# A change to a kernel

A Trainium2 kernel in raw Bass. Each change is traced through the code before it is run; then its result is given, and at the end why.

## The inputs

From the reference program:

~~~python
kernel_name = 'mk_adaln_d1_jaxref_r4_50fd78'
~~~

The reference program's inputs, by name, type and shape:

~~~text
L0_attn_x: float32 [8, 1024, 256]
L0_attn_W_q: float32 [256, 256]
L0_attn_W_k: float32 [256, 256]
L0_attn_W_v: float32 [256, 256]
L0_attn_W_o: float32 [256, 256]
L0_attn_W_down_kv: float32 [256, 64]
L0_attn_W_up_k: float32 [64, 256]
L0_attn_W_up_v: float32 [64, 256]
L0_ffn_w_gate: float32 [704, 256]
L0_ffn_w_up: float32 [704, 256]
L0_ffn_w_down: float32 [256, 704]
L0_c: float32 [8, 256]
L0_wmod: float32 [256, 1536]
~~~

## The kernel

This version passes the check below. Parts that the changes do not touch are left out, as marked.

~~~python
from contextlib import ExitStack
import concourse.bass as bass
from concourse import mybir
F32 = mybir.dt.float32
BF16 = mybir.dt.bfloat16
U32 = mybir.dt.uint32
ALU = mybir.AluOpType
ACT = mybir.ActivationFunctionType
AX = mybir.AxisListType
P = 128
B, S, D = 8, 1024, 256
H, HD, DL = 16, 16, 64
# ... lines 13 to 16 left out
TILES = S // P
HALF = 512
UH = 4
UNITS = H // UH
TERMS = 6
KROWS = TERMS * HD
# ... lines 23 to 26 left out
ROWS = KROWS + 3
TOEPLITZ = 2 * S - P
QUANT_STEPS = 10
# ... lines 30 to 37 left out
def setup_stage(nc, ctx, t, keep):
    st = ctx.enter_context(ExitStack())
    def sb(name, shape, dt):
        return st.enter_context(nc.sbuf_tensor(name, shape, dt))
    def sem(name):
        return st.enter_context(nc.semaphore(name))
# ... lines 44 to 50 left out
    mod_ps = st.enter_context(nc.psum_tensor("mod_ps", [P, HALF], F32))
    turn_ps = st.enter_context(nc.psum_tensor("turn_ps", [P, HALF], F32))
    down_ps = st.enter_context(nc.psum_tensor("down_ps", [P, HALF], F32))
# ... lines 54 to 57 left out
    block = st.enter_context(nc.Block())
    @block.sync
    def _(sp):
# ... lines 61 to 69 left out
        sp.dma_start(keep["ident"][:], t["ident"]).then_inc(weights_in, 16)
        sp.dma_start(wmod_lo[:], t["wmod"][:, 0:2 * D].rearrange("(k p) n -> p k n", p=P)).then_inc(weights_in, 16)
    @block.scalar
# ... lines 73 to 75 left out
    @block.tensor
    def _(pe):
# ... lines 78 to 85 left out
        for r in range(DC):
            for k in range(DC):
                mm = pe.transpose(turn_ps[:, (k * DC + r) * P:(k * DC + r + 1) * P],
                                  wkv[:, r, k * P:(k + 1) * P], keep["ident"][:])
# ... lines 90 to 96 left out
    @block.vector
    def _(dve):
# ... lines 99 to 110 left out
        nc.vector.tensor_scalar(keep["wq_s"][:], keep["wq"][:], float(D) ** -0.5, None, ALU.mult).then_inc(setup_done, 1)
        dve.wait_ge(setup_done, 4)
    st.close()
def project_stage(nc, ctx, t, keep):
    st = ctx.enter_context(ExitStack())
    TH = HALF // P
    BLOCKS = 8
    RING = 8
    def sb(name, shape, dt):
        return st.enter_context(nc.sbuf_tensor(name, shape, dt))
    def sem(name):
        return st.enter_context(nc.semaphore(name))
# ... lines 123 to 132 left out
    full = sb("full", [P, RING, HALF], F32)
    rest = sb("rest", [P, RING, HALF], F32)
    parts = sb("parts", [P, RING, 3, HALF], BF16)
    v_out = [sb(f"v_out{i}", [P, TH, H, VW], F32) for i in range(2)]
    xt_ps = st.enter_context(nc.psum_tensor("xt_ps", [P, DC, HALF], F32))
    q_ps = st.enter_context(nc.psum_tensor("q_ps", [P, DC, HALF], F32))
    lat_ps = st.enter_context(nc.psum_tensor("lat_ps", [P, HALF], F32))
    v_ps = st.enter_context(nc.psum_tensor("v_ps", [P, HALF], F32))
    k_ps = st.enter_context(nc.psum_tensor("k_ps", [P, DC, HALF], F32))
# ... lines 142 to 151 left out
    parts_free = [sem(f"parts_free{i}") for i in range(RING)]
    v_free = [sem(f"v_free{i}") for i in range(2)]
    block = st.enter_context(nc.Block())
# ... lines 155 to 157 left out
    @block.sync
    def _(sp):
# ... lines 160 to 165 left out
        def store(b, hf):
            for n in range(BLOCKS):
# ... lines 168 to 170 left out
                sp.dma_start(t["splits"][b, 2 * tensor + version, :, chunk * P:(chunk + 1) * P,
                                         hf * HALF:(hf + 1) * HALF].rearrange("t p c -> p t c"),
                             parts[:, n % RING]).then_inc(parts_free[n % RING], 16)
            sp.wait_ge(v_copied, 2 * (2 * b + hf) + 2)
            for u in range(UNITS):
                sp.dma_start(t["v"][b, u, :, hf * TH:(hf + 1) * TH, :],
                             v_out[hf][:, :, u * UH:(u + 1) * UH, :].rearrange("p t h c -> p t (h c)")
# ... lines 178 to 187 left out
        for i in range(RING):
            sp.wait_ge(parts_free[i], 16 * (1 + BLOCKS // RING * 2))
# ... lines 190 to 194 left out
        for i in range(RING):
            sp.wait_ge(parts_free[i], 16 * (1 + BLOCKS // RING * 2 * B))
        for i in range(2):
            sp.wait_ge(v_free[i], 16 * UNITS * (1 + B))
    @block.vector
    def _(dve):
        dve.sem_inc(x_free, 2)
        dve.sem_inc(q_free, 1)
        dve.sem_inc(k_free, 1)
# ... lines 204 to 216 left out
        def normalise(b, hf):
            h = 2 * b + hf
            dve.wait_ge(rstd_ready, h + 1)
            for i in range(TH):
                op = nc.vector.tensor_scalar(xhat[hf][:, i, :], x_in[hf][:, i, :], mean_var[:, i, 0:1],
                                             rstd[:, i:i + 1], ALU.subtract, ALU.mult)
                op.then_inc(xhat_ready, 1)
            dve.wait_ge(xhat_ready, TH * (h + 1))
            dve.sem_inc(x_free, 1)
        def splits(b, hf):
            h = 2 * b + hf
            def scaled(n):
# ... lines 229 to 231 left out
                op = nc.vector.tensor_tensor(full[:, n % RING, :], source[:, chunk, :],
                                             rows[:, version ^ tensor, hf * HALF:(hf + 1) * HALF], ALU.mult)
                op.then_inc(full_ready, 1)
                if n % 4 == 3:
                    dve.wait_ge(full_ready, BLOCKS * h + n + 1)
                    dve.sem_inc((q_free, k_free)[tensor], 1)
            def without_high(n):
                dve.wait_ge(high_ready, BLOCKS * h + n + 1)
                nc.vector.tensor_tensor(rest[:, n % RING, :], full[:, n % RING, :], parts[:, n % RING, 0, :],
# ... lines 241 to 259 left out
    @block.gpsimd
    def _(pool):
# ... lines 262 to 271 left out
        def low_parts(b, hf):
            for n in range(BLOCKS):
# ... lines 274 to 276 left out
                nc.gpsimd.tensor_tensor(parts[:, n % RING, 2, :], rest[:, n % RING, :], parts[:, n % RING, 1, :],
# ... lines 278 to 287 left out
    @block.tensor
    def _(pe):
        def turn(b, hf):
            h = 2 * b + hf
            pe.wait_ge(xhat_ready, TH * (h + 1))
            for i in range(TH):
                for k in range(DC):
                    mm = pe.transpose(xt_ps[:, k, i * P:(i + 1) * P], xhat[hf][:, i, k * P:(k + 1) * P],
                                      keep["ident"][:])
# ... lines 297 to 312 left out
        def project_kv(b, hf):
# ... lines 314 to 319 left out
            for i in range(TH):
                at = (v_ps, lat_ps)[i // 2][:, i % 2 * D:(i % 2 + 1) * D]
                mm = pe.matmul(at, lat_t[hf][:, i * P:(i + 1) * P], keep["wup_v"][:], start=True, stop=True)
                if i % 2 == 1:
                    mm.then_inc(v_ready, 1)
        def steps(b):
            for hf in range(2):
                project_q(b, hf)
                latent(b, hf)
                if later(b, hf, 1):
                    turn(*later(b, hf, 1))
                project_kv(b, hf)
        turn(0, 0)
# ... lines 333 to 335 left out
    @block.scalar
    def _(act):
        for i in range(RING):
            act.sem_inc(parts_free[i], 16)
        for i in range(2):
            act.sem_inc(v_free[i], 16 * UNITS)
        act.sem_inc(lat_free, 1)
        act.wait_ge(v_preset, 5)
        n_mod = DC * B
        def modulate(b, hf):
            h = 2 * b + hf
            count = held(act, h + 1)
            for k in range(DC):
                at = held(act, k * B + b)
# ... lines 350 to 352 left out
                nc.scalar.activation(h_t[hf][:, k, :], xt_ps[:, k, :], ACT.Identity,
                                     bias=keep["mod_cols"][:, bass.ds(at, 1)],
                                     scale=keep["mod_cols"][:, bass.ds(n_mod + at, 1)]).then_inc(h_ready, 1)
        def copy_latent(b, hf):
            h = 2 * b + hf
            act.wait_ge(lat_ready, h + 1)
            nc.scalar.activation(lat_t[hf][:], lat_ps[0:DL, :], ACT.Copy).then_inc(lat_copied, 1)
        def copy_v(b, hf):
            h = 2 * b + hf
            act.wait_ge(v_free[hf], 16 * UNITS * (b + 1))
            for i, bank in enumerate((v_ps, lat_ps)):
                act.wait_ge(v_ready, 2 * h + i + 1)
                nc.scalar.activation(
                    v_out[hf][:, 2 * i:2 * i + 2, :, 0:HD],
                    bank[:].rearrange("p (t h c) -> p t h c", t=2, h=H), ACT.Copy).then_inc(v_copied, 1)
            act.wait_ge(v_copied, 2 * (h + 1))
            act.sem_inc(lat_free, 1)
        def high(b, hf, n):
            h = 2 * b + hf
            act.wait_ge(full_ready, BLOCKS * h + n + 1)
            act.wait_ge(parts_free[n % RING], 16 * (BLOCKS // RING * h + n // RING + 1))
            nc.scalar.activation(parts[:, n % RING, 0, :], full[:, n % RING, :], ACT.Copy).then_inc(high_ready, 1)
        def middle(b, hf, n):
            act.wait_ge(rest_ready, BLOCKS * (2 * b + hf) + n + 1)
            nc.scalar.activation(parts[:, n % RING, 1, :], rest[:, n % RING, :], ACT.Copy).then_inc(middle_ready, 1)
# ... lines 378 to 391 left out
        for b in range(0, B - 1):
            steps(b)
        steps(B - 1)
    st.close()
def load_stack(sp, t, dst, terms, b, u, version, loaded):
    for n, part in enumerate(terms):
        sp.dma_start(dst[n * HD:(n + 1) * HD],
                     t["splits"][b, version, part, u * UH * HD:(u + 1) * UH * HD, :].rearrange(
                         "(h d) s -> d h s", d=HD)).then_inc(loaded, 16)
def attend_stage(nc, ctx, t, w):
    st = ctx.enter_context(ExitStack())
    STEPS = 16
    MAX_TILES = UH * TILES
    PER_STEP = MAX_TILES // STEPS
    AHEAD = MAX_TILES // 2
    DIAG = 4
    SCORE_TILES = STEPS * UH
# ... lines 409 to 414 stand in the diff
    def sb(name, shape, dt):
        return st.enter_context(nc.sbuf_tensor(name, shape, dt))
    def sem(name):
        return st.enter_context(nc.semaphore(name))
    low = [[first[0:ROWS]] + [sb(f"{n}_low{i}", [ROWS, UH, S], BF16) for i in range(1, UNITS)]
           for n, first in zip("qk", w["first_low"])]
    up = [[sb(f"{n}_up{i}", [ROWS, UH, S], BF16) for i in range(2)] for n in "qk"]
    v = [sb(f"v{i}", [P, TILES, UH, VW], F32) for i in range(2)]
    probs = sb("probs", [P, PROBS, UH, HALF], F32)
    diag = sb("diag", [P, 2, UH, P], F32)
    shift = sb("shift", [P, 2, UH, HALF], F32)
    toeplitz = w["toeplitz"]
    diag_decay = sb("diag_decay", [P, P], F32)
    unread = sb("unread", [P, 2, S], BF16)
    row_max = sb("row_max", [P, 2, UH * TILES], F32)
    max_rest = sb("max_rest", [P, UH * TILES], F32)
    max_parts = sb("max_parts", [P, 3, UH * TILES], BF16)
    max_turned = sb("max_turned", [3 * UH * TILES, P], BF16)
    max_whole = sb("max_whole", [UH * TILES, P], F32)
    ident_bf = sb("ident_bf", [P, P], BF16)
    out_t = sb("out_t", [P, OUTS, HALF], F32)
# ... lines 436 to 446 stand in the diff
    const_loaded, minus_ones_set, ident_ready = sem("const_loaded"), sem("minus_ones_set"), sem("ident_ready")
    low_loaded = [w["first_low_loaded"]] + [sem(f"low_loaded{i}") for i in range(1, UNITS)]
    up_loaded = [sem(f"up_loaded{i}") for i in range(2)]
    v_loaded = [sem(f"v_loaded{i}") for i in range(2)]
# ... lines 451 to 467 stand in the diff
        return 2 * DIAG * unit + sum(is_diagonal(j) for j in range(g))
    def steps_back(b, u, g, n):
        return (b, u, g - n) if g >= n else (b if u > 0 else b - 1, (u - 1) % UNITS, g - n + STEPS)
    def steps_on(b, u, g):
        return (b, u, g + 1) if g < STEPS - 1 else (b if u < UNITS - 1 else b + 1, (u + 1) % UNITS, 0)
    def tiles_of(b, u, g, last):
        later = 1 if g < STEPS // 2 else 2
        if last and later == 1 or isinstance(b, int) and UNITS * b + u + later >= UNITS * B:
# ... lines 476 to 481 stand in the diff
        def load_low(b, u):
            load_stack(sp, t, low[0][u], Q_TERMS, b, u, Q_LOW, low_loaded[u])
            load_stack(sp, t, low[1][u], K_TERMS, b, u, K_LOW, low_loaded[u])
        def load_up(b, u):
            load_stack(sp, t, up[0][u % 2], Q_TERMS, b, u, Q_UP, up_loaded[u % 2])
            load_stack(sp, t, up[1][u % 2], K_TERMS, b, u, K_UP, up_loaded[u % 2])
        def load_v(b, u):
            sp.dma_start(v[u % 2][:].rearrange("p k h c -> p k (h c)"), t["v"][b, u]).then_inc(v_loaded[u % 2], 16)
        def load_max_rows(unit, u):
            sp.wait_ge(max_turn_copied, 2 * (unit + 1))
            n = UH * TILES
            for q in (low[0][u], up[0][u % 2]):
                for i in range(3):
                    sp.dma_start(q[KROWS + i:KROWS + i + 1].rearrange("o h (c q) -> o (h c) q", q=P),
                                 max_turned[i * n:(i + 1) * n, :]).then_inc(max_rows_loaded, 16)
            if unit > 0:
                sp.wait_ge(shift_loaded[1], 16 * unit)
            sp.dma_start(t["max_whole"], max_whole[:]).then_inc(max_stored, 16)
        def load_shift(unit, hf):
            sp.wait_ge(max_stored, 16 * (unit + 1))
            if unit > 0:
                sp.wait_ge(diag_shifted, 2 * DIAG * (unit - 1) + DIAG * (hf + 1))
            sp.dma_start(shift[:, hf], t["max_whole"].rearrange("(h c) q -> h (c q)", c=TILES)[
                :, hf * HALF:(hf + 1) * HALF].unsqueeze(0).broadcast_to([P, UH, HALF])).then_inc(shift_loaded[hf], 16)
        def store_out(unit, hf):
            b, u, n = unit // UNITS, unit % UNITS, 2 * unit + hf
            queries = slice(hf * HALF, (hf + 1) * HALF)
            sp.wait_ge(out_copied, n + 1)
            for h in range(UH):
                sp.dma_start(t["attn_t"][b, u * UH + h, :, queries],
                             out_t[h * VW:h * VW + HD, n % OUTS, :]).then_inc(out_stored[n % OUTS], 16)
            sp.dma_start(t["sums"][b, u * UH:(u + 1) * UH, queries],
                         out_t[HD:P:VW, n % OUTS, :]).then_inc(out_stored[n % OUTS], 16)
# ... lines 515 to 522 stand in the diff
                if unit > 0:
                    sp.wait_ge(pv_done, STEPS * unit)
                load_v((unit + 1) // UNITS, (unit + 1) % UNITS)
            if unit > 0:
                store_out(unit - 1, 1)
            store_out(unit, 0)
            if nonlast:
                load_max_rows(unit + 1, (unit + 1) % UNITS)
                load_shift(unit + 1, 0)
            if unit + 3 < UNITS * B:
                load_low((unit + 3) // UNITS, (unit + 3) % UNITS)
        load_up(0, 0)
        load_v(0, 0)
        load_low(0, 1)
        load_low(0, 2)
        load_max_rows(0, 0)
        load_shift(0, 0)
        load_shift(0, 1)
        for at, source in enumerate((2, 5, 3, 4)):
            sp.dma_start(w["wmod_hi"][:, :, at, :], t["wmod"][:, source * D:(source + 1) * D].rearrange(
                "(k p) n -> p k n", p=P)).then_inc(wmod_loaded, 16)
        full = FF // P
        for dst, src in ((w["wdn"][:], t["w_down"].rearrange("(k p) n -> p k n", p=P)),
                         (w["wgu"][:, 0:full, :], t["w_gate"][0:full * P, :].rearrange("(k p) n -> p k n", p=P)),
                         (w["wgu"][0:LAST_I, full, :], t["w_gate"][full * P:FF, :]),
                         (w["wgu"][LAST_I:P, full, :], t["w_up"][0:P - LAST_I, :]),
                         (w["wgu"][:, full + 1:GC, :], t["w_up"][P - LAST_I:FF, :].rearrange("(k p) n -> p k n", p=P))):
            sp.dma_start(dst, src).then_inc(weights_loaded, 16)
        for unit in range(UNITS * B):
            step(unit)
        store_out(UNITS * B - 1, 1)
        for i in range(OUTS):
            sp.wait_ge(out_stored[i], 16 * OUT_STORES * 2 * UNITS * B // OUTS)
    @block.gpsimd
    def _(pool):
        for i in range(UNITS):
            nc.gpsimd.memset(low[1][i][KROWS:KROWS + 3], -1.0).then_inc(minus_ones_set, 1)
        for i in range(2):
            nc.gpsimd.memset(up[1][i][KROWS:KROWS + 3], -1.0).then_inc(minus_ones_set, 1)
        pool.wait_ge(const_loaded, 16)
# ... lines 563 to 576 stand in the diff
            nc.gpsimd.tensor_tensor(diag[:, g % 2], diag[:, g % 2], shift[:, hf, :, at:at + P],
                                    ALU.subtract).then_inc(diag_shifted, 1)
        def unit_steps(unit):
            for g in range(DIAG):
                if unit < LATE:
                    decay_diagonal(unit, g)
                shift_diagonal(unit, g)
            for g in range(TILES + DIAG, STEPS):
                if unit < LATE:
                    decay_diagonal(unit, g)
                shift_diagonal(unit, g)
        for unit in range(UNITS * B):
            unit_steps(unit)
# ... lines 590 to 595 stand in the diff
                if i == 0:
                    pe.wait_ge(low_loaded[u], 16 * 2 * TERMS * (b + 1))
                bank_was_free(pe, maxima_done, unit, MAX_TILES, i)
            h, qb = i // TILES, i % TILES
            mm = pe.matmul(max_ps[:, i % 2, half * HALF:(half + 1) * HALF], low[0][u][0:KROWS, h, qb * P:(qb + 1) * P],
                           low[1][u][0:KROWS, h, half * HALF:(half + 1) * HALF], start=True, stop=True)
            if half == 1:
# ... lines 603 to 641 stand in the diff
            if g == 0:
                pe.wait_ge(v_loaded[u % 2], 16 * (unit // 2 + 1))
            if kb == 0:
# ... lines 645 to 651 stand in the diff
            mm.then_inc(pv_done, 1)
        def unit_steps(b, u, first, last):
            unit = UNITS * b + u
            for g in range(STEPS):
                ahead = tiles_of(b, u, g, last)
                for h, halves in enumerate(((0,), (1, 2), (3,), ())):
                    scores(b, u, g, h)
                    if ahead:
                        for j in halves:
                            max_tile(ahead[0], ahead[1], ahead[2] + j // 2, j % 2)
                    if h == 1 and is_diagonal((g + 1) % STEPS) and not (last and g == STEPS - 1):
                        diagonals(*steps_on(b, u, g))
                if not (first and g < LAG):
                    values(*steps_back(b, u, g, LAG))
                if g == 9 and not last:
                    turn_maxima(unit + 1)
        def max_tiles(u, n):
            for i in range(n):
# ... lines 670 to 674 left out
        max_tiles(1, AHEAD)
        diagonals(0, 0, 0)
        for u in range(UNITS):
            unit_steps(0, u, u == 0, False)
        for b in range(1, B - 1):
            for u in range(UNITS):
                unit_steps(b, u, False, False)
        for u in range(UNITS):
            unit_steps(B - 1, u, False, u == UNITS - 1)
        for g in range(STEPS - LAG, STEPS):
            values(B - 1, UNITS - 1, g)
    @block.scalar
    def _(act):
        def copy_out(unit, hf):
            n = 2 * unit + hf
            act.wait_ge(pv_done, TILES * (n + 1))
            if n >= OUTS:
# ... lines 692 to 712 stand in the diff
            unit = UNITS * b + u
            last = unit == UNITS * B - 1
            for g in range(STEPS):
                if not (first and g < PROBS):
# ... lines 717 to 730 stand in the diff
        for b in range(1, B):
            for u in range(UNITS):
                unit_steps(b, u, False)
        diagonal_exp(B - 1, UNITS - 1, STEPS - 1)
        copy_out(UNITS * B - 1, 1)
    @block.vector
    def _(dve):
        nc.vector.tensor_copy(ident_bf[:], w["ident"][:]).then_inc(ident_ready, 1)
        dve.wait_ge(const_loaded, 16)
        def maxima(b, u, i):
            at = S - P - i % TILES * P
            count = held(dve, MAX_TILES * (UNITS * b + u) + i + 1)
            dve.wait_ge(const_loaded, 16)
            dve.wait_ge(max_scores_ready, count)
            nc.vector.tensor_tensor_reduce(unread[:, i % 2, :], max_ps[:, i % 2, :], toeplitz[:, at:at + S],
                                           1.0, -3.0e38, ALU.mult, ALU.max,
                                           row_max[:, u % 2, i:i + 1]).then_inc(maxima_done, 1)
        def split_maxima(b, u, part):
            unit, whole = UNITS * b + u, row_max[:, u % 2]
            if part == 0:
                dve.wait_ge(maxima_done, MAX_TILES * (unit + 1))
                nc.vector.tensor_copy(max_parts[:, 0, :], whole).then_inc(max_parts_ready, 1)
            elif part == 1:
                dve.wait_ge(max_parts_ready, 3 * unit + 1)
                nc.vector.tensor_tensor(max_rest[:], whole, max_parts[:, 0, :],
                                        ALU.subtract).then_inc(max_rest_ready, 1)
                nc.vector.tensor_tensor(max_parts[:, 1, :], whole, max_parts[:, 0, :],
                                        ALU.subtract).then_inc(max_parts_ready, 1)
            else:
                dve.wait_ge(max_rest_ready, unit + 1)
# ... lines 761 to 779 stand in the diff
        FREE_STEPS = STEPS + STEPS // 2
        def round_weights(step):
            pieces = len(weights) * QUANT_STEPS
# ... lines 783 to 790 stand in the diff
                              weight_scale).then_inc(weight_step, 1)
        def unit_steps(b, u, last):
            unit = UNITS * b + u
            following = (b, u + 1) if u < UNITS - 1 else (b + 1, 0)
            for g in range(STEPS):
                ahead = tiles_of(b, u, g, last)
                for i in range(PER_STEP):
                    if ahead:
# ... lines 799 to 806 stand in the diff
                    round_weights(STEPS * (u - UNITS) + g + FREE_STEPS)
        for i in range(MAX_TILES):
# ... lines 809 to 815 stand in the diff
            unit_steps(0, u, False)
        for b in range(1, B - 1):
            for u in range(UNITS):
                unit_steps(b, u, False)
        for u in range(UNITS):
            unit_steps(B - 1, u, u == UNITS - 1)
        dve.wait_ge(weight_step, QUANT_STEPS * len(weights))
        dve.wait_ge(wmod_loaded, 16 * 4)
    st.close()
def in_blocks(v):
    return v.rearrange("p (n c) -> p n c", c=FP4_BLOCK)
def by_block(v):
    return v.unsqueeze(2).broadcast_to([P, v.shape[-1], FP4_BLOCK])
def quantise_step(nc, step, x, buf, scale_part):
    width = x.shape[-1]
    n = width // FP4_BLOCK
    amax, scale, inverse, lowered = (scale_part[:, i, 0:n] for i in range(4))
# ... lines 833 to 835 left out
    if step == 1:
        return nc.vector.tensor_scalar(scale, amax, 1.0 / 6.0, 1e-12, ALU.mult, ALU.max)
    if step == 2:
        return nc.vector.reciprocal(inverse, scale)
    if step == 3:
        return nc.vector.tensor_scalar(lowered, inverse, 1.0 - 2.0 ** -24, None, ALU.mult)
    if step == 4:
        return nc.vector.tensor_tensor(in_blocks(unit_x), in_blocks(x), by_block(lowered), ALU.mult)
    if step == 5:
        return nc.vector.tensor_scalar(magic.bitcast(U32), unit_x.bitcast(U32), 0x7F800000, None, ALU.bitwise_and)
    if step == 6:
        return nc.vector.tensor_scalar(magic, magic, 1.0, 1.5 * 2.0 ** 22, ALU.max, ALU.mult)
# ... lines 848 to 851 left out
    return nc.vector.tensor_tensor(in_blocks(x), in_blocks(unit_x), by_block(scale), ALU.mult)
def scale_step(nc, step, x, unit_x, scale_part, floor):
# ... lines 854 to 857 left out
    if step == 1:
        return nc.vector.scalar_tensor_tensor(scale, amax, 1.0 / 6.0, floor[:, 0:n], ALU.mult, ALU.max)
    if step == 2:
        return nc.vector.reciprocal(inverse, scale)
    return nc.vector.scalar_tensor_tensor(in_blocks(unit_x), in_blocks(x), 1.0 - 2.0 ** -24, by_block(inverse),
                                          ALU.mult, ALU.mult)
def feed_setup_stage(nc, ctx, t, w):
    st = ctx.enter_context(ExitStack())
    def sb(name, shape, dt):
        return st.enter_context(nc.sbuf_tensor(name, shape, dt))
    def sem(name):
        return st.enter_context(nc.semaphore(name))
# ... lines 870 to 879 left out
    row_ps = st.enter_context(nc.psum_tensor("row_ps", [P, 2, 2, HALF], F32))
    mod_ps = st.enter_context(nc.psum_tensor("wmod_ps", [P, 2, HALF], F32))
    turn_ps = st.enter_context(nc.psum_tensor("wturn_ps", [P, 2, HALF], F32))
# ... lines 883 to 887 left out
    block = st.enter_context(nc.Block())
    MOD_STEPS, SCALINGS = 6, 3
    GU_GROUPS = [(k, j) for k in range(DC) for j in range(0, GC, 4)]
    @block.sync
# ... lines 892 to 897 left out
    @block.gpsimd
    def _(pool):
        nc.gpsimd.tensor_copy(select[:], w["ident"][0:B, 0:B].unsqueeze(2).broadcast_to([B, B, P])
                              ).then_inc(select_ready, 1)
    @block.tensor
    def _(pe):
# ... lines 904 to 910 left out
        for i in range(IC):
# ... lines 912 to 914 left out
            for k in range(DC):
                mm = pe.transpose(turn_ps[0:r, n % 2, k * P:(k + 1) * P], wdn[:, k, i * P:i * P + r], w["ident"][:])
            mm.then_inc(w_turned, 1)
            n += 1
        for k, j0 in GU_GROUPS:
            pe.wait_ge(w_copied, n - 1)
            for j in range(j0, min(j0 + 4, GC)):
                mm = pe.transpose(turn_ps[:, n % 2, (j - j0) * P:(j - j0 + 1) * P], wgu[:, j, k * P:(k + 1) * P],
                                  w["ident"][:])
# ... lines 924 to 937 left out
    @block.scalar
    def _(act):
        def copy_rows(b):
            act.wait_ge(rows_ready, b + 1)
            nc.scalar.activation(w["rows"][:, b].rearrange("p a n -> p (a n)"), row_ps[:, b % 2, 1, :],
                                 ACT.Copy).then_inc(rows_copied, 1)
        n = 0
        for i in range(IC):
            r = P if i < IC - 1 else LAST_I
            act.wait_ge(w_turned, n + 1)
            nc.scalar.activation(wd_t[0:r, i, :], turn_ps[0:r, n % 2, 0:D], ACT.Copy).then_inc(w_copied, 1)
            n += 1
        for k, j0 in GU_GROUPS:
            j1 = min(j0 + 4, GC)
            act.wait_ge(w_turned, n + 1)
            nc.scalar.activation(w["wgu_t"][:, k, j0 * P:j1 * P], turn_ps[:, n % 2, 0:(j1 - j0) * P],
                                 ACT.Copy).then_inc(w_copied, 1)
# ... lines 955 to 957 left out
    @block.vector
    def _(dve):
        dve.wait_ge(mod_ready, 1)
        gates = mod_ps[0:B, 0, :].rearrange("p (a n) -> p a n", a=2)
        nc.vector.tensor_scalar(sign[:], gates, 0.0, 2.0, ALU.is_ge, ALU.mult).then_inc(mod_step, 1)
# ... lines 963 to 965 left out
        nc.vector.tensor_scalar(mod[:, 3, :], mod_ps[0:B, 1, D:2 * D], -1.0, -1.0, ALU.mult, ALU.add).then_inc(mod_step, 1)
        dve.wait_ge(mod_step, 4)
        nc.vector.tensor_tensor(size[:], gates, sign[:], ALU.mult).then_inc(mod_step, 1)
        dve.wait_ge(mod_step, 5)
        nc.vector.scalar_tensor_tensor(mod[:, 0:2, :], size[:], 0.25, sign[:], ALU.max, ALU.mult).then_inc(mod_step, 1)
# ... lines 971 to 975 left out
        for b in range(B):
            dve.wait_ge(rows_ready, b + 1)
            ga, gb = row_ps[:, b % 2, 0, 0:D], row_ps[:, b % 2, 0, D:2 * D]
            nc.vector.tensor_tensor(w["wo_g"][:, b], wo[:], ga.unsqueeze(1).broadcast_to([P, DC, D]),
                                    ALU.mult).then_inc(gated, 1)
            nc.vector.tensor_tensor(w["wd_g"][:, b, 0:full], wd_t[:, 0:full, :],
                                    gb.unsqueeze(1).broadcast_to([P, full, D]), ALU.mult).then_inc(gated, 1)
            nc.vector.tensor_tensor(w["wd_g"][0:LAST_I, b, full], wd_t[0:LAST_I, full, :], gb[0:LAST_I],
                                    ALU.mult).then_inc(gated, 1)
        dve.wait_ge(gated, SCALINGS * B)
    st.close()
def feed_stage(nc, ctx, t, w):
    st = ctx.enter_context(ExitStack())
# ... lines 989 to 999 left out
    def sb(name, shape, dt):
        return st.enter_context(nc.sbuf_tensor(name, shape, dt))
    def sem(name):
        return st.enter_context(nc.semaphore(name))
# ... lines 1004 to 1028 left out
    gu_ps = st.enter_context(nc.psum_tensor("gu_ps", [P, 3 * HALF], F32))
    turn_ps = st.enter_context(nc.psum_tensor("fturn_ps", [P, HALF], F32))
    out_ps = st.enter_context(nc.psum_tensor("fout_ps", [P, HALF], F32))
    down_ps = st.enter_context(nc.psum_tensor("fdown_ps", [P, HALF], F32))
    hid_ps = st.enter_context(nc.psum_tensor("hid_ps", [P, 2 * HALF], F32))
# ... lines 1034 to 1049 left out
    block = st.enter_context(nc.Block())
# ... lines 1051 to 1061 left out
    @block.sync
    def _(sp):
        def load(b, i):
# ... lines 1065 to 1072 left out
            for k in range(DC):
                sp.dma_start(inverse_in[i % 4][:, k, :], t["inverse"][b, k * heads:(k + 1) * heads, tokens].unsqueeze(
                    1).broadcast_to([heads, HD, P])).then_inc(tile_loaded[i % 4], 16)
# ... lines 1076 to 1081 left out
    @block.tensor
    def _(pe):
# ... lines 1084 to 1100 left out
        def turn_hidden(b, i):
            pe.wait_ge(hid_done, TILES * b + i + 1)
            pe.wait_ge(hid_copied, 2 * (TILES * b + i))
            for c in range(IC):
                rows = P if c < IC - 1 else LAST_I
                mm = pe.transpose(hid_ps[0:rows, c * P:(c + 1) * P], hid[i % 2][:, c * P:c * P + rows], w["ident"][:])
            mm.then_inc(hid_turned, 1)
        def turn_input(b, i):
# ... lines 1109 to 1111 left out
            for k in range(DC):
                mm = pe.transpose(turn_ps[:, k * P:(k + 1) * P], h2[i % 4][:, k * P:(k + 1) * P],
                                  w["ident"][:])
# ... lines 1115 to 1136 left out
    @block.scalar
    def _(act):
        for i in range(2):
            act.sem_inc(y_free[i], 16)
        def copy_turned(b, i):
            act.wait_ge(h2_turned, TILES * b + i + 1)
            nc.scalar.activation(turned[i % 2][:].rearrange("p k n -> p (k n)"), turn_ps[:, 0:DC * P],
                                 ACT.Copy).then_inc(turned_copied, 1)
# ... lines 1145 to 1151 left out
        def normalise(b, i):
# ... lines 1153 to 1157 left out
            nc.scalar.activation(normed[:], centred[:], ACT.Copy, scale=rstd[:]).then_inc(normed_ready, 1)
# ... lines 1159 to 1178 left out
        def copy_hidden(b, i):
# ... lines 1180 to 1182 left out
            nc.scalar.activation(hid_t[i % 2][:, 0:full, :].rearrange("p c n -> p (c n)"),
                                 hid_ps[:, 0:full * P], ACT.Copy).then_inc(hid_copied, 1)
            nc.scalar.activation(hid_t[i % 2][0:LAST_I, full, :], hid_ps[0:LAST_I, full * P:(full + 1) * P],
                                 ACT.Copy).then_inc(hid_copied, 1)
# ... lines 1187 to 1189 left out
        def iteration(b, i):
            if tile_at(b, i, MODULATE):
                normalise(*tile_at(b, i, MODULATE))
            if tile_at(b, i, TURN_INPUT):
                copy_turned(*tile_at(b, i, TURN_INPUT))
# ... lines 1195 to 1209 left out
    @block.gpsimd
    def _(pool):
# ... lines 1212 to 1217 left out
        def normalise_attention(b, i):
# ... lines 1219 to 1223 left out
            nc.gpsimd.tensor_tensor(attn[i % 2][:], attn_in[i % 4][:], inverse_in[i % 4][:],
                                    ALU.mult).then_inc(attn_ready, 1)
# ... lines 1226 to 1228 left out
        def modulate(b, i):
# ... lines 1230 to 1235 left out
            nc.gpsimd.tensor_tensor(scaled[:], normed[:], w["rows"][:, b, 1, :], ALU.mult).then_inc(scaled_ready, 1)
# ... lines 1237 to 1239 left out
        def input_product(b, i):
            n = TILES * b + i
            pool.wait_ge(h2_step, H2_STEPS * (n + 1))
            nc.gpsimd.tensor_tensor(in_blocks(h2[i % 4][:]), in_blocks(h2_buf[i % 2][0][:]),
                                    by_block(h2_scale[i % 2][:, 1, :]), ALU.mult).then_inc(h2_done, 1)
        def hidden_product(b, i):
# ... lines 1246 to 1250 left out
            nc.gpsimd.tensor_tensor(in_blocks(hid[i % 2][:]), in_blocks(unit_x[:]),
                                    by_block(hid_scale[i % 2][:, 1, :]), ALU.mult).then_inc(hid_done, 1)
# ... lines 1253 to 1264 left out
    @block.vector
    def _(dve):
        dve.sem_inc(down_free, 1)
# ... lines 1268 to 1304 left out
        def hidden(b, i):
# ... lines 1306 to 1309 left out
            nc.vector.tensor_tensor(hid[i % 2][:], gu_ps[:, FF:GU], silu[:], ALU.mult).then_inc(hid_ready, 1)
# ... lines 1311 to 1353 left out
def block_kernel(nc, x, wq, wk, wv, wo, w_down_kv, w_up_k, w_up_v, w_gate, w_up, w_down, c, wmod,
                 ident, decay_rows, toeplitz, diag_decay, out, stages="spaf"):
    t = {"x": x, "wq": wq, "wk": wk, "wv": wv, "wo": wo, "w_down_kv": w_down_kv, "w_up_k": w_up_k,
         "w_up_v": w_up_v, "w_gate": w_gate, "w_up": w_up, "w_down": w_down, "c": c, "wmod": wmod,
         "ident": ident, "decay_rows": decay_rows, "toeplitz": toeplitz,
         "diag_decay": diag_decay, "out": out}
    t["splits"] = nc.dram_tensor("splits", (B, 4, 3, D, S), BF16, kind="Internal").ap()
    t["v"] = nc.dram_tensor("v_padded", (B, UNITS, P, TILES, UH * VW), F32, kind="Internal").ap()
# ... lines 1362 to 1364 left out
    t["max_whole"] = nc.dram_tensor("max_whole_dram", (UH * TILES, P), F32, kind="Internal").ap()
    with ExitStack() as ctx:
        def sb(stack, name, shape, dt=F32):
            return stack.enter_context(nc.sbuf_tensor(name, shape, dt))
        w = {"ident": sb(ctx, "ident_sb", [P, P]), "silu_c": sb(ctx, "silu_c", [P, DC, B]),
             "wgu": sb(ctx, "wgu", [P, GC, D]), "wdn": sb(ctx, "wdn", [P, DC, FF]),
             "wmod_hi": sb(ctx, "wmod_hi", [P, DC, 4, D])}
        with ExitStack() as middle:
            w["first_low"] = [sb(middle, n + "_low0", [P, UH, S], BF16) for n in "qk"]
# ... lines 1374 to 1395 left out
def constants():
# ... lines 1397 to 1402 left out
    return {
        "ident": np.eye(P, dtype=np.float32),
        "decay_rows": np.ascontiguousarray(np.broadcast_to(rows.astype(np.float32), (P, 2, S))),
        "toeplitz": np.exp(-2.0 * decay * np.maximum(ahead, 0)).astype(np.float32),
        "diag_decay": np.exp(-2.0 * decay * np.maximum(behind, 0)).astype(np.float32),
# ... lines 1408 to 1423 left out
~~~

## The check

Each version is built for the chip and then run in the instruction-level simulator with its race detector on. The run must end, and the outputs must be finite and agree with the reference within bounds. A version can fail by a data race, a semaphore race, a deadlock, NaN or inf, wrong values, a read of memory that it has not written, or a refusal by the build. The simulator fills memory that was never written with NaN and refuses most reads of bytes that still belong to an earlier tile.

## Change 1, to the kernel above

~~~diff
--- before.py
+++ after.py
@@ -409,6 +409,7 @@
     LAG = 2
     PROBS = 4
     DIAG_EXP = 1
+    RING = 3
     LATE = UNITS * B - 2
     OUTS = 4
     OUT_STORES = UH + 1
@@ -436,11 +437,8 @@
     weight_buf = [first[:].rearrange("p h s -> p (h s)").bitcast(F32) for first in w["first_low"]]
     weight_scale = weight_buf[0][:, GU:GU + 4 * (GU // FP4_BLOCK)].rearrange("p (a n) -> p a n", a=4)
     max_ps = st.enter_context(nc.psum_tensor("max_ps", [P, 2, S], F32))
-    score_ps = st.enter_context(nc.psum_tensor("score_ps", [P, 2, HALF], F32))
-    side_ps = st.enter_context(nc.psum_tensor("side_ps", [P, UH, P], F32))
+    score_ps = st.enter_context(nc.psum_tensor("score_ps", [P, RING, HALF], F32))
     pv_ps = st.enter_context(nc.psum_tensor("pv_ps", [P, HALF], F32))
-    turned_max = side_ps[0:3 * UH * TILES, 0, 0:P // 2].bitcast(BF16)
-    turned_whole = side_ps[0:UH * TILES, 1, :]
     weights_loaded, weight_step = sem("weights_loaded"), sem("weight_step")
     wmod_loaded = sem("wmod_loaded")
     max_stored, shift_loaded = sem("max_stored"), [sem(f"shift_loaded{i}") for i in range(2)]
@@ -451,17 +449,31 @@
     max_rows_loaded = sem("max_rows_loaded")
     max_scores_ready, max_parts_ready, max_rest_ready = (
         sem("max_scores_ready"), sem("max_parts_ready"), sem("max_rest_ready"))
-    max_turn_ready, max_turn_copied = sem("max_turn_ready"), sem("max_turn_copied")
-    scores_ready, pv_done = sem("scores_ready"), sem("pv_done")
-    diag_ready, diag_copied, diag_decayed, diag_shifted, diag_exp_done = (
-        sem("diag_ready"), sem("diag_copied"), sem("diag_decayed"), sem("diag_shifted"), sem("diag_exp_done"))
+    max_turn_copied = sem("max_turn_copied")
+    ring_ready, ring_drained, pv_done = sem("ring_ready"), sem("ring_drained"), sem("pv_done")
+    diag_decayed, diag_shifted, diag_exp_done = sem("diag_decayed"), sem("diag_shifted"), sem("diag_exp_done")
     out_copied = sem("out_copied")
     out_stored = [sem(f"out_stored{i}") for i in range(OUTS)]
-    maxima_done, exp_done = sem("maxima_done"), sem("exp_done")
+    maxima_done = sem("maxima_done")
     block = st.enter_context(nc.Block())
+    def ring_order_table():
+        return {tile: i for i, tile in enumerate(ring_order())}
     def bank_was_free(eng, done, unit, per_unit, i):
         if not (isinstance(unit, int) and per_unit * unit + i < 2):
             eng.wait_ge(done, per_unit * unit + i - 1)
+    def ring_order():
+        yield "turn", 0
+        yield "diagonal", 0, 0
+        for unit in range(UNITS * B):
+            for g in range(STEPS):
+                for h in range(UH):
+                    yield "score", unit, g, h
+                    if h == 1 and g < STEPS - 1 and is_diagonal(g + 1):
+                        yield "diagonal", unit, g + 1
+                    if h == 1 and g == STEPS - 1 and unit < UNITS * B - 1:
+                        yield "diagonal", unit + 1, 0
+                if g == 9 and unit < UNITS * B - 1:
+                    yield "turn", unit + 1
     def is_diagonal(g):
         return g % TILES // DIAG == g // TILES
     def diagonals_before(unit, g):
@@ -476,6 +488,7 @@
             return None
         first = (g * PER_STEP + AHEAD) % MAX_TILES
         return (b, u + later, first) if u + later < UNITS else (b + 1, (u + later) % UNITS, first)
+    ring_at = ring_order_table()
     @block.sync
     def _(sp):
         sp.dma_start(diag_decay[:], t["diag_decay"]).then_inc(const_loaded, 16)
@@ -515,8 +528,7 @@
         def step(unit):
             nonlast = unit < UNITS * B - 1
             if unit > 0:
-                sp.wait_ge(exp_done, SCORE_TILES * unit)
-                sp.wait_ge(diag_copied, 2 * DIAG * unit)
+                sp.wait_ge(ring_drained, ring_at["score", unit, 0, 0])
                 load_shift(unit, 1)
             if nonlast:
                 load_up((unit + 1) // UNITS, (unit + 1) % UNITS)
@@ -563,14 +575,14 @@
         pool.wait_ge(minus_ones_set, UNITS + 2)
         def decay_diagonal(unit, g):
             n = diagonals_before(unit, g)
-            pool.wait_ge(diag_copied, n + 1)
+            pool.wait_ge(ring_drained, ring_at["diagonal", unit, g] + 1)
             if n > 0:
                 pool.wait_ge(diag_shifted, n)
             nc.gpsimd.tensor_tensor(diag[:, g % 2], diag[:, g % 2], diag_decay[:].unsqueeze(1).broadcast_to([P, UH, P]),
                                     ALU.mult).then_inc(diag_decayed, 1)
         def shift_diagonal(unit, g):
             n, hf, at = diagonals_before(unit, g), g // TILES, g % DIAG * P
-            pool.wait_ge(diag_copied if unit >= LATE else diag_decayed, n + 1)
+            pool.wait_ge(diag_decayed, n + 1)
             if n > 0:
                 pool.wait_ge(diag_shifted, n)
             pool.wait_ge(shift_loaded[hf], 16 * (unit + 1))
@@ -590,6 +602,11 @@
     @block.tensor
     def _(pe):
         pe.wait_ge(ident_ready, 1)
+        def ring_free(*tile):
+            at = ring_at[tile]
+            if at >= RING:
+                pe.wait_ge(ring_drained, at - RING + 1)
+            return at % RING
         def max_tile(b, u, i, half):
             unit = UNITS * b + u
             if half == 0:
@@ -603,39 +620,37 @@
                 mm.then_inc(max_scores_ready, 1)
         def turn_maxima(unit):
             pe.wait_ge(max_parts_ready, 3 * (unit + 1))
-            if unit > 0:
-                pe.wait_ge(diag_copied, 2 * DIAG * unit - DIAG)
-            pe.transpose(turned_max, max_parts[:].rearrange("p t n -> p (t n)"), ident_bf[:])
-            pe.transpose(turned_whole, row_max[:, unit % 2], w["ident"][:]).then_inc(max_turn_ready, 1)
+            bank = score_ps[:, ring_free("turn", unit), :]
+            pe.transpose(bank[0:3 * UH * TILES, 0:P // 2].bitcast(BF16),
+                         max_parts[:].rearrange("p t n -> p (t n)"), ident_bf[:])
+            pe.transpose(bank[0:UH * TILES, P:2 * P], row_max[:, unit % 2], w["ident"][:]).then_inc(ring_ready, 1)
         def scores(b, u, g, h):
             hf, kb = g // TILES, g % TILES
-            unit, i = UNITS * b + u, UH * g + h
+            unit = UNITS * b + u
             if g == 0 and h == 0:
                 pe.wait_ge(up_loaded[u % 2], 16 * 2 * TERMS * (2 * b + u // 2 + 1))
                 pe.wait_ge(max_rows_loaded, 16 * 6 * (unit + 1))
             q0, q1 = hf * HALF, (hf + 1) * HALF
             turn = max(q0, min(kb * P, q1))
             ks = slice(kb * P, (kb + 1) * P)
-            bank_was_free(pe, exp_done, unit, SCORE_TILES, i)
+            slot = ring_free("score", unit, g, h)
             if turn > q0:
-                mm = pe.matmul(score_ps[:, i % 2, 0:turn - q0], up[1][u % 2][:, h, ks],
+                mm = pe.matmul(score_ps[:, slot, 0:turn - q0], up[1][u % 2][:, h, ks],
                                up[0][u % 2][:, h, q0:turn], start=True, stop=True)
             if is_diagonal(g):
                 turn += P
             if q1 > turn:
-                mm = pe.matmul(score_ps[:, i % 2, turn - q0:HALF], low[1][u][:, h, ks],
+                mm = pe.matmul(score_ps[:, slot, turn - q0:HALF], low[1][u][:, h, ks],
                                low[0][u][:, h, turn:q1], start=True, stop=True)
-            mm.then_inc(scores_ready, 1)
+            mm.then_inc(ring_ready, 1)
         def diagonals(b, u, g):
             unit, kb = UNITS * b + u, g % TILES
             ks = slice(kb * P, (kb + 1) * P)
-            if g == 0 and unit == 0 or g == TILES + DIAG and unit < UNITS * B - 1:
-                pe.wait_ge(max_turn_copied, 2 * (unit + 1 + (g > 0)))
-            pe.wait_ge(diag_copied, diagonals_before(unit, g))
+            slot = ring_free("diagonal", unit, g)
             for h in range(UH):
-                mm = pe.matmul(side_ps[:, h, :], low[1][u][0:KROWS, h, ks], low[0][u][0:KROWS, h, ks],
+                mm = pe.matmul(score_ps[:, slot, h * P:(h + 1) * P], low[1][u][0:KROWS, h, ks], low[0][u][0:KROWS, h, ks],
                                start=True, stop=True)
-            mm.then_inc(diag_ready, 1)
+            mm.then_inc(ring_ready, 1)
         def values(b, u, g):
             hf, kb = g // TILES, g % TILES
             unit = UNITS * b + u
@@ -645,7 +660,7 @@
                 pe.wait_ge(out_copied, 2 * unit + hf)
             if is_diagonal(g):
                 pe.wait_ge(diag_exp_done, diagonals_before(unit, g + 1))
-            pe.wait_ge(exp_done, SCORE_TILES * unit + UH * (g + 1))
+            pe.wait_ge(ring_drained, ring_at["score", unit, g, UH - 1] + 1)
             for h in range(UH):
                 mm = pe.matmul(pv_ps[h * VW:(h + 1) * VW, :], v[u % 2][:, kb, h, :], probs[:, g % PROBS, h, :],
                                start=(kb == 0), stop=(kb == TILES - 1))
@@ -692,21 +707,37 @@
                 act.wait_ge(out_stored[n % OUTS], 16 * OUT_STORES * (n // OUTS))
             nc.scalar.activation(out_t[:, n % OUTS, :], pv_ps[:], ACT.Copy).then_inc(out_copied, 1)
         def exp(unit, g, h):
-            i = UH * g + h
-            first = P if is_diagonal(g) and g % DIAG == 0 else 0
-            end = HALF - P if is_diagonal(g) and g % DIAG == DIAG - 1 else HALF
-            act.wait_ge(scores_ready, SCORE_TILES * unit + i + 1)
-            nc.scalar.activation(probs[:, g % PROBS, h, first:end], score_ps[:, i % 2, first:end],
-                                 ACT.Exp).then_inc(exp_done, 1)
+            at = ring_at["score", unit, g, h]
+            block = g % DIAG * P
+            pieces = [(0, block), (block + P, HALF)] if is_diagonal(g) else [(0, HALF)]
+            act.wait_ge(ring_ready, at + 1)
+            for first, end in pieces:
+                if first < end:
+                    op = nc.scalar.activation(probs[:, g % PROBS, h, first:end], score_ps[:, at % RING, first:end],
+                                              ACT.Exp)
+            op.then_inc(ring_drained, 1)
         def copy_diagonal(b, u, g):
-            n = diagonals_before(UNITS * b + u, g)
-            act.wait_ge(diag_ready, n + 1)
+            n, at = diagonals_before(UNITS * b + u, g), ring_at["diagonal", UNITS * b + u, g]
+            act.wait_ge(ring_ready, at + 1)
             if n >= 2:
                 act.wait_ge(diag_exp_done, n - 1)
-            nc.scalar.activation(diag[:, g % 2], side_ps[:], ACT.Copy).then_inc(diag_copied, 1)
+            nc.scalar.activation(diag[:, g % 2].rearrange("p h n -> p (h n)"), score_ps[:, at % RING, :],
+                                 ACT.Copy).then_inc(ring_drained, 1)
+        def copy_turned(unit):
+            at = ring_at["turn", unit]
+            bank = score_ps[:, at % RING, :]
+            act.wait_ge(ring_ready, at + 1)
+            if unit > 0:
+                act.wait_ge(max_rows_loaded, 16 * 6 * unit)
+                act.wait_ge(max_stored, 16 * unit)
+            nc.scalar.activation(max_turned[:], bank[0:3 * UH * TILES, 0:P // 2].bitcast(BF16),
+                                 ACT.Copy).then_inc(max_turn_copied, 1)
+            nc.scalar.activation(max_whole[:], bank[0:UH * TILES, P:2 * P], ACT.Copy).then_inc(max_turn_copied, 1)
+            act.wait_ge(max_turn_copied, 2 * (unit + 1))
+            act.sem_inc(ring_drained, 1)
         def diagonal_exp(b, u, g):
             unit, at = UNITS * b + u, g % DIAG * P
-            act.wait_ge(exp_done, SCORE_TILES * unit + UH * (g + 1))
+            act.wait_ge(ring_drained, ring_at["score", unit, g, UH - 1] + 1)
             act.wait_ge(diag_shifted, diagonals_before(unit, g + 1))
             nc.scalar.activation(probs[:, g % PROBS, :, at:at + P], diag[:, g % 2], ACT.Exp).then_inc(diag_exp_done, 1)
         def unit_steps(b, u, first):
@@ -717,14 +748,17 @@
                     act.wait_ge(pv_done, STEPS * unit + g - PROBS + 1)
                 for h in range(UH):
                     exp(unit, g, h)
+                    if h == 0 and g == 2 and not first:
+                        copy_out(unit - 1, 1)
+                    if h == 0 and g == TILES + 2:
+                        copy_out(unit, 0)
                     if h == DIAG_EXP and not (first and g == 0) and is_diagonal((g - 1) % STEPS):
                         diagonal_exp(*steps_back(b, u, g, 1))
-                if is_diagonal((g + 1) % STEPS) and unit + (g == STEPS - 1) < LATE:
-                    copy_diagonal(*steps_on(b, u, g))
-                if g == 1 and not first:
-                    copy_out(unit - 1, 1)
-                if g == TILES + 1:
-                    copy_out(unit, 0)
+                    if h == 1 and is_diagonal((g + 1) % STEPS) and not (last and g == STEPS - 1):
+                        copy_diagonal(*steps_on(b, u, g))
+                if g == 9 and not last:
+                    copy_turned(unit + 1)
+        copy_turned(0)
         copy_diagonal(0, 0, 0)
         for u in range(UNITS):
             unit_steps(0, u, u == 0)
@@ -761,19 +795,10 @@
                 dve.wait_ge(max_parts_ready, 3 * unit + 2)
                 nc.vector.tensor_tensor(max_parts[:, 2, :], max_rest[:], max_parts[:, 1, :],
                                         ALU.subtract).then_inc(max_parts_ready, 1)
-        def copy_turned(unit):
-            dve.wait_ge(max_turn_ready, unit + 1)
-            dve.wait_ge(max_rows_loaded, 16 * 6 * unit)
-            if unit > 0:
-                dve.wait_ge(max_stored, 16 * unit)
-            nc.vector.tensor_copy(max_turned[:], turned_max).then_inc(max_turn_copied, 1)
-            nc.vector.tensor_copy(max_whole[:], turned_whole).then_inc(max_turn_copied, 1)
         def decay_diagonal(b, u, g):
-            n = diagonals_before(UNITS * b + u, g)
-            dve.wait_ge(diag_ready, n + 1)
-            dve.wait_ge(diag_exp_done, n - 1)
-            nc.vector.tensor_tensor(diag[:, g % 2], side_ps[:], diag_decay[:].unsqueeze(1).broadcast_to([P, UH, P]),
-                                    ALU.mult).then_inc(diag_copied, 1)
+            dve.wait_ge(ring_drained, ring_at["diagonal", UNITS * b + u, g] + 1)
+            nc.vector.tensor_tensor(diag[:, g % 2], diag[:, g % 2], diag_decay[:].unsqueeze(1).broadcast_to([P, UH, P]),
+                                    ALU.mult).then_inc(diag_decayed, 1)
         gu = w["wgu"][:].rearrange("p k n -> p (k n)")
         weights = (w["wdn"][:].rearrange("p k n -> p (k n)"), gu[:, 0:GU], gu[:, GU:2 * GU])
         SPLIT_AT = ((7, 1), (8, 0), (8, 1))
@@ -783,8 +808,7 @@
             for n in range(pieces * step // FREE_STEPS, pieces * (step + 1) // FREE_STEPS):
                 if n == 0:
                     dve.wait_ge(weights_loaded, 16 * 5)
-                    dve.wait_ge(exp_done, SCORE_TILES * (UNITS * (B - 1) + 1))
-                    dve.wait_ge(diag_copied, 2 * DIAG * (UNITS * (B - 1) + 1))
+                    dve.wait_ge(ring_drained, ring_at["score", UNITS * (B - 1) + 1, 0, 0])
                 else:
                     dve.wait_ge(weight_step, n)
                 quantise_step(nc, n % QUANT_STEPS, weights[n // QUANT_STEPS], weight_buf,
@@ -799,8 +823,6 @@
                         maxima(ahead[0], ahead[1], ahead[2] + i)
                     if not last and (g, i) in SPLIT_AT:
                         split_maxima(*following, SPLIT_AT.index((g, i)))
-                    if not last and (g, i) == (10, 0):
-                        copy_turned(unit + 1)
                 if is_diagonal((g + 1) % STEPS) and LATE <= unit + (g == STEPS - 1) < UNITS * B:
                     decay_diagonal(*steps_on(b, u, g))
                 if not ahead:
@@ -809,7 +831,6 @@
             maxima(0, 0, i)
         for i in range(3):
             split_maxima(0, 0, i)
-        copy_turned(0)
         for i in range(AHEAD):
             maxima(0, 1, i)
         for u in range(UNITS):
~~~

### Trace

1. The diff in order.
 - `RING = 3` is added. `score_ps` becomes [P, 3, 512] fp32, and `side_ps` with its two views goes.
 - `ring_ready` and `ring_drained` replace `scores_ready`, `exp_done`, `diag_ready`, `diag_copied` and `max_turn_ready`. `diag_decayed` stays.
 - `ring_order()` numbers turns, diagonals and scores.
 - SP `step` waits on `ring_drained`.
 - Pool `decay_diagonal` waits on `ring_drained`; `shift_diagonal` always waits on `diag_decayed`.
 - PE `turn_maxima`, `scores` and `diagonals` use ring slots; `values` waits on `ring_drained`.
 - ACT `exp` works in pieces; `copy_diagonal` covers every unit; `copy_turned` moves here from DVE; `copy_out` moves to g = 2 and g = 10.
 - DVE `decay_diagonal` works in place on `diag` and increments `diag_decayed`; `copy_turned` leaves DVE; `round_weights` waits on `ring_drained`.

2. PSUM space. `max_ps` takes 8 KiB (4 banks), `score_ps` 3 banks, `pv_ps` 1, which is 8 of 8. Each slot is one whole bank, so PE writing slot 1 while ACT reads slot 0 shares no bank. Closed.

3. Does the ring order match on PE and ACT? The table starts turn 0, diagonal (0,0), score (0,0,0), (0,0,1), diagonal (0,1), score (0,0,2): indices 0 to 5. PE `unit_steps` issues `scores(h)`, then `diagonals` after h == 1, and the turn after g == 9. ACT runs `copy_turned(0)`, `copy_diagonal(0,0,0)`, then `exp` with `copy_diagonal` at h == 1 and `copy_turned` after g == 9. At unit 31, g = 15, `not (last and g == STEPS - 1)` skips the diagonal on both. Index 3 reuses slot 0 and waits for `ring_drained` >= 1, the turn's drain. The orders agree.

4. Can `ring_drained` be met by the wrong increment? Only ACT raises it. `copy_turned` does so by `sem_inc` after `act.wait_ge(max_turn_copied, 2 * (unit + 1))`, so both copies are complete, and the earlier ACT operations with them, since the Trainium skill's PSUM page gives ScalarE as strict FIFO. Closed. In `exp`, only the second piece carries the increment; the same FIFO statement carries the first piece.

5. Does `exp` read unwritten PSUM? For g = 1, PE writes columns 0:128 and 256:512; the pieces are (0,128) and (256,512). For g = 0 the first piece is empty and (128,512) remains. For g = 3, (0,384) remains and (512,512) is empty. `op` is always bound. Closed.

6. Do the moved `copy_out` calls deadlock? At unit u, g = 2, after `exp(2,0)`, ACT needs `pv_done` 16u. PE issues values(u-1,15) in step 1, before score (u,2,0). Their `diag_exp_done` came from ACT at g = 0, h = 1. For g = 10, values(u,7) is issued in PE step 9. Neither waits on the other for ever.

7. DVE lost its wait on `max_turn_ready`, which ordered the PE transpose's reads of `max_parts` and `row_max` before their next DVE writes. Is that open now? The transpose for unit+1 is issued at PE g = 9. The next part 0 follows `maxima` calls that waited on `max_scores_ready` for tiles issued later on PE, and matmuls complete in program order. `row_max` slot reuse at g = 8 of the next unit follows in the same way. Closed.

8. SP reuse. `step(unit)` waits for `ring_at["score", unit, 0, 0]`, thus all scores and diagonals of unit-1 are drained before `load_up(unit+1)` and `load_low(unit+3)`. `round_weights` waits for score (29,0,0), thus unit 28, the last user of `low[0][0]` and `low[1][0]`, is done. Closed.

9. `diag_decayed` now has two incrementing engines. Pool raises it for units below `LATE` = 4*8-2 = 30; DVE for 30 and 31. With 8 diagonals per unit, Pool owns indices 0 to 239 and DVE 240 to 255. Index 239 is unit 29, g = 15; index 240 is unit 30, g = 0. Pool issues decay 239, then `pool.wait_ge(diag_decayed, n + 1)`, which is >= 240. Can DVE's first increment arrive before Pool's last?

10. What orders DVE's index 240?
 - `dve.wait_ge(ring_drained, ring_at["diagonal", 30, 0] + 1)` is met by ACT `copy_diagonal(30, 0)`, executed in unit 29, g = 15, h = 1.
 - That copy waits for `diag_exp_done` >= 239, so exps 0 to 238, which imply shifts 0 to 238. The exp of 239 comes at unit 30, g = 0. Decay 239 is therefore not implied.
 - DVE's `maxima` calls at unit 29, g = 15 wait on PE tiles. PE then has reached values no later than g = 13, so no wait on decay 239 is inherited.
 - The old DVE body took `diag_ready` n+1, and PE's `diagonals` had waited for `diag_copied` n. Those waits serialised the increments across the handover, and both are removed.

11. The concrete schedule. Pool decay 239 waits for `diag_shifted` 239 and starts about when ACT begins diagonal_exp(14). ACT then runs that exp and copies diagonal 240; DVE multiplies `diag[:, 0]`. Pool works on `diag[:, 1]`, so the decays do not touch one another. If DVE ends first, `diag_decayed` goes 239 to 240 by DVE's increment, and Pool's wait passes while decay 239 may be unfinished. The shift then reads and writes `diag[:, 1]` too early. The Trainium skill's GPSIMD page says consecutive Pool instructions are no barrier between its cores, so the wait matters. Even where Pool wins in time, nothing orders the two increments around the wait.

12. After the handover, DVE 241 and later come from one engine, with ACT's `diag_exp_done` chain behind them. The fault sits at the one boundary.

13. Weighing: ring, banks, turn and copy order close. The unordered Pool and DVE increments of `diag_decayed` at the wait for 240 do not close on any schedule, because the ordering edge is missing. The early `diag` access is only its consequence. The forecast is a semaphore race at the end of unit 29.

Verdict before the run: it fails with a semaphore race (chance of passing: 6 in 100).

### Result

The version failed with a semaphore race.

~~~text
SemaphoreRace: DVE (I-29056) increments semaphore 172:diag_decayed from 240 to 241 and is not ordered after Pool (I-6556)'s wait for it >= 240, which can be met by Pool (I-6553) (incremented it to 240) and also by this update: on hardware the wait may pass after either.
~~~

## Trying a fix

Steps 9 to 11 found this: Pool's 240 is decay 239, and DVE's update from 240 to 241 is decay 240. DVE must follow the increments that Pool's wait counts; a `diag_decayed` wait in DVE's `decay_diagonal` supplies that without delaying the copies. No other printed semaphore of the ring changes producer.

~~~diff
--- before.py
+++ after.py
@@ -797,4 +797,5 @@
                                         ALU.subtract).then_inc(max_parts_ready, 1)
         def decay_diagonal(b, u, g):
+            dve.wait_ge(diag_decayed, diagonals_before(UNITS * b + u, g))
             dve.wait_ge(ring_drained, ring_at["diagonal", UNITS * b + u, g] + 1)
             nc.vector.tensor_tensor(diag[:, g % 2], diag[:, g % 2], diag_decay[:].unsqueeze(1).broadcast_to([P, UH, P]),
~~~

DVE now waits for 240 before it can produce 241, so its update follows every increment that Pool's wait counted. From 241 on the wait names DVE's own completed work. The new risk is a deadlock, but decay 239 needs only the copy made at unit 29, g = 14 and shift 238, neither of which waits for DVE's decay 240. A fault in units 30 and 31 that the stop hid is the remaining doubt. Chance of passing: 88 in 100.

The patched version passed the check.

The run confirms that the fault is gone and that units 30 and 31 end clean; the patched version was not run on a chip. The patch cures the fault and gives up the overlap of Pool's decay 239 with DVE's decay 240, which use different halves of `diag`. From decay 241 on it only adds a wait on DVE's own previous decay. The sentence before the run, "No other printed semaphore of the ring changes producer", passes over `max_turn_copied`: it moves from DVE to ACT, but wholly, so it has no handover between two engines.

## Why change 1 failed

The rule concerns a wait for at least a count: an increment that the wait did not count, and that could help meet it in place of one it counted, must be ordered after the wait, or after the increments that the wait counted. Before the change `diag_decayed` was raised by Pool alone, and the late shifts waited on `diag_copied`.

On a chip the wait could pass before decay 239 completes. Harm is unsettled: decay and shift both cover `diag[:, 1]` from partition 0, so each Q7 core rereads its own partitions, and the skill page warns only of partitions a different core wrote. Not run.

The trace in hindsight. Steps 9 and 10 decided it. The result settles step 9's question.

Step 4, "only the second piece carries the increment", is false where `exp` issues one piece: at g = 3 the first piece carries it.

Step 10, "Those waits serialised the increments across the handover", is false for `diag_decayed`. The removed waits ordered `diag_copied`, which ACT and DVE shared.

Step 11, "no barrier between its cores, so the wait matters", is false as an argument. Decay and shift start at the same partition, so each core reads what it wrote itself, while that warning is about partitions that a different core wrote.

The pass of the patched version showed no second fault.

To carry over. When a change makes a second engine increment a semaphore that took one engine's increments, check for each wait for at least a count on it, at the handover first, that every increment which the wait does not count, and which could help meet it in place of one it counts, is ordered after the wait, or after the increments that the wait counts.
